# A change to a kernel

A Trainium2 kernel in raw Bass. Each change is traced through the code before it is run; then its result is given, and at the end why.

## The kernel

This version passes the check below.

~~~python
from contextlib import ExitStack
import numpy as np
import concourse.bass as bass
from concourse import mybir
P = 128
B = 2048
D = 128
NF = 27
DENSE = 26
QUAD = 32
SPG = P // QUAD
GROUPS = P // SPG
TILES = B // P
BT = 4
NB = TILES // BT
SB = BT * P
ONEHOT = [1, 5, 8, 12, 13, 14, 21, 24]
GATHERED = [f for f in range(26) if f not in ONEHOT]
NG = len(GATHERED)
NO = len(ONEHOT)
OH_ROWS = 1000
OH_K = 8
OH_P = OH_ROWS // OH_K
OH_SPLIT = 112
TCH = 4
TF = (NG + TCH - 1) // TCH
GC = 4
CG = GROUPS // GC
GS = 2
IDB = 3
IR, IW = 3, 172
NS = 3
ND = 1 + NO - NS
COLUMN_OF = GATHERED + ONEHOT[NO - 1:] + ONEHOT[NO - NS:NO - 1] + [DENSE] + ONEHOT[:NO - NS]
NPAIR = NF * (NF - 1) // 2
HALF = (NF - 1) // 2
TOP = NF - HALF
PITCH = NF + HALF
ZK = 3
ZP = NPAIR // ZK
H1, H2 = 512, 256
M1, M2 = H1 // P, H2 // P
F32 = mybir.dt.float32
F32R = mybir.dt.float32r
I32 = mybir.dt.int32
ALU = mybir.AluOpType
ACT = mybir.ActivationFunctionType
JOBS = [(b, 0, SB) for b in range(NB - 1)] + [(NB - 1, 0, 2 * P), (NB - 1, 2 * P, 3 * P)]
TAIL_JOB = (NB - 1, SB - P, SB)
def pair_order():
    return [(g, (g + k) % NF) for g in range(NF) for k in range(1, HALF + 1)]
def top1_row_order():
    first = {}
    for i in range(NF):
        for j in range(i + 1, NF):
            first[(i, j)] = len(first)
    rows = []
    for a, b in pair_order():
        i, j = sorted((COLUMN_OF[a], COLUMN_OF[b]))
        rows.append(first[(i, j)])
    return rows + list(range(NPAIR, NPAIR + D))
def tile_steps(t):
    b, u = divmod(t, BT)
    last = b == NB - 1
    T = [("T", t, c) for c in range(TF)]
    G = [("G", t, c) for c in range(GC)]
    Z = [("Z", t - 1)]
    PL = [("P", t + 1)] if t + 1 < TILES else []
    O = [("O", b + 1, m) for m in range(NO)]
    def L(job):
        return [("L", job, 1, m) for m in range(M1)] + [("L", job, 2, m) for m in range(M2)] + [("L", job, 3, 0)]
    J = L(b - 1) if b else []
    N, E = L(NB - 1), L(NB)
    if t == 0:
        A = [("O", 0, m) for m in range(NO - 1)]
        S = [("S", m) for m in range(NO - 1)]
        return (S[0:4] + A[0:1] + S[4:5] + A[1:2] + S[5:6] + T[0:1] + A[2:3] + S[6:7] + T[1:2] + A[3:4] + T[2:3]
                + A[4:5] + T[3:4] + A[5:6] + T[4:5] + A[6:7] + [("P", 0)] + O[0:1] + G[0:1] + PL + G[1:2] + O[1:2] + G[2:4])
    if t == TILES - 1:
        return T[0:1] + N[4:5] + T[1:2] + N[5:6] + T[2:3] + Z + T[3:4] + N[6:7] + T[4:5] + G + E[0:4]
    if last and u == 0:
        return T[0:2] + J[0:0] + T[2:4] + Z + T[4:5] + J[0:2] + G[0:1] + PL + G[1:2] + J[2:3] + G[2:4]
    if last and u == 1:
        return T[0:2] + J[3:4] + T[2:3] + Z + T[3:5] + J[4:5] + G[0:1] + PL + G[1:2] + J[5:6] + G[2:4]
    if last:
        return T[0:2] + J[6:7] + T[2:3] + Z + T[3:5] + N[0:2] + G[0:1] + PL + G[1:2] + N[2:4] + G[2:4]
    if u == 0:
        return T[0:2] + O[0:1] + T[2:3] + Z + T[3:4] + J[0:1] + T[4:5] + O[1:2] + J[1:2] + G[0:1] + PL + G[1:4]
    if u == 1 and b == 0:
        return T[0:2] + O[2:3] + T[2:3] + Z + T[3:4] + O[3:4] + T[4:5] + G[0:1] + PL + G[1:4]
    if u == 1:
        return T[0:2] + J[2:3] + T[2:3] + O[2:3] + T[3:4] + J[3:4] + T[4:5] + Z + O[3:4] + G[0:1] + PL + G[1:4]
    if u == 2:
        return T[0:2] + J[4:5] + T[2:4] + Z + O[4:5] + T[4:5] + G[0:1] + PL + G[1:2] + O[5:6] + G[2:4]
    return T[0:2] + J[5:6] + T[2:4] + Z + O[6:7] + T[4:5] + J[6:7] + O[7:8] + G[0:1] + PL + G[1:4]
def beside(step):
    return step[0] == "L" and step[1] >= NB - 2 and step[3] % 2 == 1
END = [("Z", TILES - 1), ("L", NB, 2, 0), ("L", NB, 2, 1), ("L", NB, 3, 0)]
TAIL = [("L", 1, m) for m in range(M1)] + [("L", 2, m) for m in range(M2)] + [("L", 3, 0)]
def bank_uses():
    steps = [s for t in range(TILES) for s in tile_steps(t) if s[0] in "ZL"] + END
    return [s for s in steps if not beside(s)], [s for s in steps if beside(s)]
BACK_INDEX, PROD_INDEX = [{s: i for i, s in enumerate(uses)} for uses in bank_uses()]
def onehots_of(t):
    return [s for s in tile_steps(t) if s[0] == "O" and s[1] > 0]
def ahead_of(t):
    if t + 1 == TILES or not onehots_of(t + 1):
        return 0, 0, 0, 0
    steps = [s for s in tile_steps(t) if s[0] in "GO"]
    return (0, 6, 0, 0) if steps[-3][0] == "O" else (2, 1, 2, 1)
def order_of(b, m):
    return NO * b + m - (b > 0)
NP = NO * NB - 1
def build(nc, dense_t, ids, ids_t, w1, b1, w2, b2, w3, out, tables):
    with ExitStack() as ctx:
        def sb(name, shape, dt=F32):
            return ctx.enter_context(nc.sbuf_tensor(name, shape, dt))
        def psum(name, shape):
            return ctx.enter_context(nc.psum_tensor(name, shape, F32))
        def sem(name):
            return ctx.enter_context(nc.semaphore(name))
        ct = sb("ct", [P, 2, GROUPS, SPG, QUAD])
        gat = sb("gat", [P, GS, NG, D])
        idx = sb("idx", [P, TILES, 26], I32)
        idb = sb("idb", [P, IDB, IR, IW + 1], I32)
        tab_hi = sb("tab_hi", [P, NO, OH_K, D], F32R)
        tab_lo = sb("tab_lo", [P, NO, OH_K, D], F32R)
        ring = sb("ring", [P, OH_K, IR * IW], F32R)
        oh = sb("oh", [P, 2, ND, SB])
        oh_last = sb("oh_last", [P, NS, SB])
        rowid_i = sb("rowid_i", [P, OH_K], I32)
        rowid = sb("rowid", [P, OH_K])
        ident = sb("ident", [P, P])
        z1 = sb("z1", [P, GROUPS, NF])
        z2 = sb("z2", [P, NF, PITCH])
        zc = sb("zc", [P, NPAIR])
        zt = sb("zt", [P, ZK, SB])
        w1z = sb("w1z", [P, ZK, H1])
        w1d = sb("w1d", [P, H1])
        w2s = sb("w2s", [P, M1, H2])
        w3s = sb("w3s", [P, M2])
        b1s = sb("b1s", [P, M1])
        b2s = sb("b2s", [P, M2])
        h1 = sb("h1", [P, M1, SB])
        h2 = sb("h2", [P, M2, SB])
        front = psum("front", [P, 2, TCH, P])
        prod = psum("prod", [P, SB])
        gram = psum("gram", [P, 4, SB])
        back = psum("back", [P, SB])
        tail_banks = [front[:, i, :, :].rearrange("p f s -> p (f s)") for i in range(2)]
        tail_banks += [gram[:, i, :] for i in range(4)]
        tail_banks += [front[:, 0, 1:TCH, :].rearrange("p f s -> p (f s)")]
        ids_in = sem("ids_in")
        id_rows_in = sem("id_rows_in")
        rows_ready = sem("rows_ready")
        spread = sem("spread")
        spread_copied = sem("spread_copied")
        ids_rest_in = sem("ids_rest_in")
        dense_in = [sem(f"dense_in{i}") for i in range(2)]
        gathered = [[sem(f"gathered{i}_{c}") for c in range(TF)] for i in range(GS)]
        idb_in = [sem(f"idb_in{i}") for i in range(IDB)]
        table_in = [sem(f"table_in{m}") for m in range(NO)]
        weights_in = sem("weights_in")
        rowid_made = sem("rowid_made")
        ident_zeroed = sem("ident_zeroed")
        ident_ready = sem("ident_ready")
        rowid_ready = sem("rowid_ready")
        pads_ready = sem("pads_ready")
        hi_ready = sem("hi_ready")
        lo_ready = sem("lo_ready")
        transposed = sem("transposed")
        front_free = sem("front_free")
        built = sem("built")
        used = sem("used")
        prod_free = sem("prod_free")
        placed = sem("placed")
        gram_done = sem("gram_done")
        gram_act = sem("gram_act")
        gram_dve = sem("gram_dve")
        z1_turned = sem("z1_turned")
        z2_wrapped = sem("z2_wrapped")
        pairs_ready = sem("pairs_ready")
        back_done = sem("back_done")
        back_free = sem("back_free")
        beside_done = sem("beside_done")
        tail_done = sem("tail_done")
        tail_free = sem("tail_free")
        y_ready = sem("y_ready")
        y_out = sem("y_out")
        def fill_columns(c):
            return range(c * TCH, min((c + 1) * TCH, NG))
        def extra(t, c):
            return 1 if t < BT and c == TF - 1 else 0
        def extra_rows(t):
            return oh_last[:, 0, t * D:(t + 1) * D]
        def gathers_landed(t, c):
            return sum(len(fill_columns(c)) + extra(i, c) for i in range(t % GS, t + 1, GS))
        def raw_table(m):
            if m < 2:
                return gat[0:OH_P, GS - 1, m * OH_K:(m + 1) * OH_K, :].rearrange("p i d -> p (i d)")
            if m < 5:
                return oh[0:OH_P, 1, 2 * (m - 2):2 * (m - 1), :].rearrange("p e s -> p (e s)")
            if m < 7:
                return h1[0:OH_P, 2 * (m - 5):2 * (m - 4), :].rearrange("p m s -> p (m s)")
            return zt[0:OH_P, 0:2, :].rearrange("p k s -> p (k s)")
        id_rows = idb[0:NO, 0, :, :].rearrange("p r c -> p (r c)")[:, 0:SB]
        id_rows_f = tab_lo[0:NO, NO - 1, 0:BT, :].rearrange("p k s -> p (k s)")
        pick_row = tab_hi[0:NO, NO - 1, :, :]
        ids_homes = [h2[:, 0, :], h2[:, 1, :], zt[:, 2, :]]
        def spread_ids(m):
            return gram[:, m % 4, :]
        def gram_bank(n):
            return gram[:, n % 4, 0:CG * 2 * NF].rearrange("p (i f) -> p i f", f=2 * NF)
        def products_home(b, m):
            return oh[:, b % 2, 1 + m, :] if m < NO - NS else oh_last[:, (m + 1 - (NO - NS)) % NS, :]
        yrow = h1[0:1, 0, :]
        block = ctx.enter_context(nc.Block())
        @block.sync
        def _(sp):
            def load_idb(n):
                b, m = divmod(n + 1, NO)
                if n >= NO - 1 + IDB:
                    sp.wait_ge(built, OH_K * (n - IDB + 1))
                src = ids_t[m:m + 1, b * IR * IW:(b + 1) * IR * IW].rearrange("a (r c) -> a r c", r=IR)
                sp.dma_start(idb[:, n % IDB, :, 0:IW], src.to_broadcast([P, IR, IW])).then_inc(idb_in[n % IDB], 16)
            def load_dense(b):
                sp.dma_start(oh[:, b % 2, 0, :], dense_t[:, b * SB:(b + 1) * SB]).then_inc(dense_in[b % 2], 16)
            def store(job, columns):
                b, lo, hi = columns
                sp.wait_ge(y_ready, job + 1)
                sp.dma_start(out[b * SB + lo:b * SB + hi, :].rearrange("s a -> a s"), yrow[0:1, lo:hi]
                             ).then_inc(y_out, 16)
            sp.dma_start(idx[:, 0, :], ids[:, 0:26]).then_inc(ids_in, 16)
            sp.dma_start(id_rows, ids_t[:, 0:SB]).then_inc(id_rows_in, 16)
            for m in range(NO):
                src = tables[ONEHOT[m]].rearrange("(p k) d -> p (k d)", k=OH_K)
                for lo, hi in ((0, OH_SPLIT), (OH_SPLIT, OH_P)):
                    sp.dma_start(raw_table(m)[lo:hi, :], src[lo:hi, :]).then_inc(table_in[m], 16)
                if m == 1:
                    sp.dma_start(idx[:, 1:TILES, :], ids[:, 26:].rearrange("p (t f) -> p t f", f=26)
                                 ).then_inc(ids_rest_in, 16)
            sp.wait_ge(rows_ready, 2)
            for n in range(NO - 1, NO - 1 + IDB):
                load_idb(n)
            load_dense(0)
            sp.dma_start(w1z[0:ZP, :, :], w1[0:NPAIR, :].rearrange("(k p) n -> p k n", p=ZP)).then_inc(weights_in, 16)
            sp.dma_start(w1d[:, :], w1[NPAIR:NPAIR + D, :]).then_inc(weights_in, 16)
            sp.dma_start(w2s[:, :, :], w2.rearrange("(k p) n -> p k n", p=P)).then_inc(weights_in, 16)
            with nc.allow_non_contiguous_dma(reason="small vectors, one element per partition"):
                sp.dma_start(w3s[:, :], w3.rearrange("(k p) n -> p (k n)", p=P)).then_inc(weights_in, 16)
                sp.dma_start(b1s[:, :], b1.rearrange("(k p) -> p k", p=P)).then_inc(weights_in, 16)
                sp.dma_start(b2s[:, :], b2.rearrange("(k p) -> p k", p=P)).then_inc(weights_in, 16)
            sp.wait_ge(lo_ready, NO)
            load_dense(1)
            for b in range(NB):
                for m in range(NO):
                    if order_of(b + 1, m) + IDB < NP:
                        load_idb(order_of(b + 1, m) + IDB)
                    if m == 2 and 2 <= b + 1 < NB:
                        sp.wait_ge(back_done, BACK_INDEX[("L", b - 1, 1, M1 - 1)] + 1)
                        sp.wait_ge(placed, BT * b)
                        load_dense(b + 1)
                if b > 0:
                    store(b - 1, JOBS[b - 1])
            for job in range(NB - 1, len(JOBS)):
                store(job, JOBS[job])
            store(len(JOBS), TAIL_JOB)
            sp.wait_ge(y_out, 16 * (len(JOBS) + 1))
        @block.gpsimd
        def _(pool):
            def gather(t):
                if t == GS - 1:
                    pool.wait_ge(lo_ready, 2)
                    pool.nop(nofuse=True)
                if t >= GS:
                    pool.wait_ge(transposed, TF * (t - GS + 1))
                    pool.nop(nofuse=True)
                for c in range(TF):
                    for i in fill_columns(c):
                        f = GATHERED[i]
                        nc.gpsimd.indirect_dma_start(
                            out=gat[:, t % GS, i, :], out_offset=None, in_=tables[f][:, :],
                            in_offset=bass.IndirectOffsetOnAxis(ap=idx[:, t, f:f + 1], axis=0),
                        ).then_inc(gathered[t % GS][c], 16)
                if t < BT:
                    f = ONEHOT[NO - 1]
                    nc.gpsimd.indirect_dma_start(
                        out=extra_rows(t), out_offset=None, in_=tables[f][:, :],
                        in_offset=bass.IndirectOffsetOnAxis(ap=idx[:, t, f:f + 1], axis=0),
                    ).then_inc(gathered[t % GS][TF - 1], 16)
            nc.gpsimd.iota(rowid_i[:, :], pattern=[[1, OH_K]], base=0, channel_multiplier=OH_K).then_inc(rowid_made, 1)
            nc.gpsimd.memset(ident[:, :], 0.0).then_inc(ident_zeroed, 1)
            pool.wait_ge(ident_zeroed, 1)
            nc.gpsimd.affine_select(out=ident[:, :], in_=ident[:, :], compare_op=ALU.not_equal, fill=1.0, base=0,
                                    pattern=[[-1, P]], channel_multiplier=1).then_inc(ident_ready, 1)
            nc.gpsimd.memset(ct[:, :, :, :, NF:QUAD], 0.0).then_inc(pads_ready, 1)
            pool.wait_ge(ids_in, 16)
            pool.nop(nofuse=True)
            gather(0)
            pool.wait_ge(ids_rest_in, 16)
            pool.nop(nofuse=True)
            for t in range(1, TILES):
                gather(t)
        @block.tensor
        def _(pe):
            def transpose_fill(t, c):
                cols = fill_columns(c)
                pe.wait_ge(gathered[t % GS][c], 16 * gathers_landed(t, c))
                if TF * t + c >= 2:
                    pe.wait_ge(front_free, TF * t + c - 1)
                for n, col in enumerate(cols):
                    ins = nc.tensor.transpose(front[:, (TF * t + c) % 2, n, :], gat[:, t % GS, col, :], ident[:, :])
                if extra(t, c):
                    ins = nc.tensor.transpose(front[:, (TF * t + c) % 2, len(cols), :], extra_rows(t), ident[:, :])
                ins.then_inc(transposed, 1)
            def onehot_products(b, m):
                n = order_of(b, m)
                if n == 0:
                    pe.wait_ge(hi_ready, 1)
                    for k in range(OH_K):
                        pe.wait_ge(built, k + 1)
                        nc.tensor.matmul(prod[:, :], tab_hi[0:OH_P, m, k, :], ring[0:OH_P, k, 0:SB],
                                         start=(k == 0), stop=False)
                    pe.wait_ge(lo_ready, 1)
                    for k in range(OH_K):
                        nc.tensor.matmul(prod[:, :], tab_lo[0:OH_P, m, k, :], ring[0:OH_P, k, 0:SB],
                                         start=False, stop=(k == OH_K - 1)).then_inc(used, 1)
                    return
                if b == 0 or (b, m) == (1, NO - 1):
                    pe.wait_ge(hi_ready, m + 1)
                    pe.wait_ge(lo_ready, m + 1)
                if n > 0:
                    pe.wait_ge(prod_free, n)
                for k in range(OH_K):
                    pe.wait_ge(built, OH_K * n + k + 1)
                    nc.tensor.matmul(prod[:, :], tab_hi[0:OH_P, m, k, :], ring[0:OH_P, k, 0:SB],
                                     start=(k == 0), stop=False)
                    nc.tensor.matmul(prod[:, :], tab_lo[0:OH_P, m, k, :], ring[0:OH_P, k, 0:SB],
                                     start=False, stop=(k == OH_K - 1)).then_inc(used, 1)
            def spread_field(m):
                if m == 0:
                    pe.wait_ge(rows_ready, 2)
                if m >= 4:
                    pe.wait_ge(spread_copied, m - 3)
                nc.tensor.matmul(spread_ids(m), pick_row[:, m, :], id_rows_f, start=True, stop=True).then_inc(spread, 1)
            def gram_chunk(t, c):
                n = GC * t + c
                if n < 4:
                    pe.wait_ge(spread_copied, NO - 1)
                if c == 0:
                    pe.wait_ge(front_free, TF * (t + 1))
                    pe.wait_ge(placed, t + 1)
                    if t == 0:
                        pe.wait_ge(pads_ready, 1)
                if n >= 4:
                    pe.wait_ge(gram_act, n - 3)
                    pe.wait_ge(gram_dve, n - 3)
                for i in range(CG):
                    for h in range(2):
                        two = ct[:, t % 2, c * CG + i, 2 * h:2 * h + 2, :]
                        ins = nc.tensor.matmul(gram_bank(n)[64 * h:64 * (h + 1), i, :].rearrange("p (j f) -> p j f", j=2),
                                               two.rearrange("p j f -> p (j f)"), two[:, :, 0:NF], start=True, stop=True)
                ins.then_inc(gram_done, 1)
            def bank_clear(step):
                if step in PROD_INDEX:
                    pe.wait_ge(prod_free, NP + PROD_INDEX[step])
                elif BACK_INDEX[step] > 0:
                    pe.wait_ge(back_free, BACK_INDEX[step])
            def inputs_ready(job, n):
                if n == 1:
                    b, _, hi = JOBS[job]
                    pe.wait_ge(back_free, BACK_INDEX[("Z", BT * b + hi // P - 1)] + 1)
                    return
                for m in range((M1, M2)[n - 2]):
                    step = ("L", job, n - 1, m)
                    if step in PROD_INDEX:
                        pe.wait_ge(prod_free, NP + PROD_INDEX[step] + 1)
                    else:
                        pe.wait_ge(back_free, BACK_INDEX[step] + 1)
            def turn_pairs(t):
                pe.wait_ge(pairs_ready, t + 1)
                bank_clear(("Z", t))
                for k in range(ZK):
                    ins = nc.tensor.transpose(back[0:ZP, k * P:(k + 1) * P], zc[:, k * ZP:(k + 1) * ZP], ident[:, :])
                ins.then_inc(back_done, 1)
            def layer_block(bank, columns, n, m):
                b, lo, hi = columns
                units = slice(m * P, (m + 1) * P)
                dst = bank[:, 0:hi - lo]
                if n == 1:
                    nc.tensor.matmul(dst, w1d[:, units], oh[:, b % 2, 0, lo:hi], start=True, stop=False)
                    for k in range(ZK):
                        ins = nc.tensor.matmul(dst, w1z[0:ZP, k, units], zt[0:ZP, k, lo:hi],
                                               start=False, stop=(k == ZK - 1))
                elif n == 2:
                    for k in range(M1):
                        ins = nc.tensor.matmul(dst, w2s[:, k, units], h1[:, k, lo:hi], start=(k == 0), stop=(k == M1 - 1))
                else:
                    for k in range(M2):
                        for j in range((hi - lo) // P):
                            ins = nc.tensor.matmul(bank[QUAD * j:QUAD * j + 1, 0:P], w3s[:, k:k + 1],
                                                   h2[:, k, lo + j * P:lo + (j + 1) * P],
                                                   start=(k == 0), stop=(k == M2 - 1))
                return ins
            def layer_step(job, n, m):
                if (job, n, m) == (0, 1, 0):
                    pe.wait_ge(weights_in, 16 * 6)
                bank_clear(("L", job, n, m))
                if m == 0:
                    inputs_ready(job, n)
                if beside(("L", job, n, m)):
                    layer_block(prod, JOBS[job], n, m).then_inc(beside_done, 1)
                else:
                    layer_block(back, JOBS[job], n, m).then_inc(back_done, 1)
            pe.wait_ge(ident_ready, 1)
            for t in range(TILES):
                for kind, *q in tile_steps(t):
                    if kind == "T":
                        transpose_fill(*q)
                    elif kind == "S":
                        spread_field(*q)
                    elif kind == "O":
                        onehot_products(*q)
                    elif kind == "G":
                        gram_chunk(*q)
                    elif kind == "Z":
                        turn_pairs(*q)
                    elif kind == "L":
                        layer_step(*q)
            turn_pairs(TILES - 1)
            layer_step(NB, 2, 0)
            layer_step(NB, 2, 1)
            pe.wait_ge(back_free, BACK_INDEX[("Z", TILES - 1)] + 1)
            for i, (_, n, m) in enumerate(TAIL):
                if (n, m) == (2, 0):
                    layer_step(NB, 3, 0)
                if n > 1:
                    pe.wait_ge(tail_free, M1 if n == 2 else M1 + M2)
                layer_block(tail_banks[i], TAIL_JOB, n, m).then_inc(tail_done, 1)
        @block.scalar
        def _(act):
            def split_high(m):
                act.wait_ge(table_in[m], 32)
                nc.scalar.copy(tab_hi[0:OH_P, m, :, :].rearrange("p k d -> p (k d)"), raw_table(m)).then_inc(hi_ready, 1)
            def copy_products(b, m):
                n = order_of(b, m)
                act.wait_ge(used, OH_K * (n + 1))
                if (b, m) == (1, 0):
                    act.wait_ge(lo_ready, NO - 1)
                if b > 0 and m == NO - NS:
                    act.wait_ge(placed, BT * b)
                nc.scalar.copy(products_home(b, m), prod[:, :]).then_inc(prod_free, 1)
            def place_columns(t):
                b, u = divmod(t, BT)
                if u == 0:
                    act.wait_ge(prod_free, order_of(b + 1, 0))
                    act.wait_ge(dense_in[b % 2], 16 * (b // 2 + 1))
                if t >= 2:
                    act.wait_ge(gram_done, GC * (t - 1))
                src = oh[:, b % 2, :, u * P:(u + 1) * P].rearrange("p e (j g) -> p e j g", j=SPG)
                nc.scalar.copy(ct[:, t % 2, :, :, NG + NS:NF].rearrange("p g j e -> p e j g"), src)
                first = 1 if b == 0 else 0
                src = oh_last[:, first:NS, u * P:(u + 1) * P].rearrange("p e (j g) -> p e j g", j=SPG)
                nc.scalar.copy(ct[:, t % 2, :, :, NG + first:NG + NS].rearrange("p g j e -> p e j g"), src
                               ).then_inc(placed, 1)
            def copy_fill(t, c):
                act.wait_ge(transposed, TF * t + c + 1)
                cols = fill_columns(c)
                n = len(cols) + extra(t, c)
                src = front[:, (TF * t + c) % 2, 0:n, :].rearrange("p f (j g) -> p f j g", j=SPG)
                nc.scalar.copy(ct[:, t % 2, :, :, cols.start:cols.start + n].rearrange("p g j f -> p f j g"), src
                               ).then_inc(front_free, 1)
            def copy_gram(t, c):
                act.wait_ge(gram_done, GC * t + c + 1)
                if c == 0 and t > 0:
                    act.wait_ge(z1_turned, t)
                for j in (0, 1):
                    ins = nc.scalar.copy(z1[QUAD * j:QUAD * (j + 1), c * CG:(c + 1) * CG, :],
                                         gram_bank(GC * t + c)[QUAD * j:QUAD * (j + 1), :, NF * (j % 2):NF * (j % 2 + 1)])
                ins.then_inc(gram_act, 1)
            def copy_pairs(t):
                u = t % BT
                if t == 0:
                    act.wait_ge(lo_ready, NO)
                act.wait_ge(back_done, BACK_INDEX[("Z", t)] + 1)
                nc.scalar.copy(zt[0:ZP, :, u * P:(u + 1) * P], back[0:ZP, 0:ZK * P].rearrange("p (k s) -> p k s", k=ZK)
                               ).then_inc(back_free, 1)
            def finish_block(bank, columns, job, n, m, free):
                _, lo, hi = columns
                if n < 3:
                    h, bias = ((h1, b1s), (h2, b2s))[n - 1]
                    if (n, m) == (1, 0) and 0 < job < NB:
                        act.wait_ge(y_out, 16 * job)
                    nc.scalar.activation(h[:, m, lo:hi], bank[:, 0:hi - lo], ACT.Relu, bias=bias[:, m:m + 1]
                                         ).then_inc(free, 1)
                else:
                    for j in range((hi - lo) // P):
                        ins = nc.scalar.copy(yrow[0:1, lo + j * P:lo + (j + 1) * P], bank[QUAD * j:QUAD * j + 1, 0:P])
                    ins.then_inc(y_ready, 1)
                    if free is not tail_free:
                        act.wait_ge(y_ready, job + 1)
                        act.nop(nofuse=True).then_inc(free, 1)
            def finish_step(job, n, m):
                if (job, n, m) == (0, 1, 0):
                    act.wait_ge(weights_in, 16 * 6)
                if beside(("L", job, n, m)):
                    act.wait_ge(beside_done, PROD_INDEX[("L", job, n, m)] + 1)
                    finish_block(prod, JOBS[job], job, n, m, prod_free)
                else:
                    act.wait_ge(back_done, BACK_INDEX[("L", job, n, m)] + 1)
                    finish_block(back, JOBS[job], job, n, m, back_free)
            def copy_spread(m):
                act.wait_ge(spread, m + 1)
                if m >= 3:
                    act.wait_ge(built, OH_K * (m - 2))
                nc.scalar.copy(ids_homes[m % 3], spread_ids(m)).then_inc(spread_copied, 1)
            for m in range(3):
                copy_spread(m)
            split_high(0)
            split_high(1)
            for t in range(TILES):
                for kind, *q in tile_steps(t):
                    if kind == "T":
                        copy_fill(*q)
                    elif kind == "O":
                        if q[0] == 0 and q[1] + 2 < NO - 1:
                            split_high(q[1] + 2)
                        copy_products(*q)
                        if q[0] == 0 and q[1] + 3 < NO - 1:
                            copy_spread(q[1] + 3)
                        if tuple(q) == (0, NO - 2):
                            split_high(NO - 1)
                    elif kind == "P":
                        place_columns(*q)
                    elif kind == "G":
                        copy_gram(*q)
                    elif kind == "Z":
                        copy_pairs(*q)
                    elif kind == "L":
                        finish_step(*q)
            copy_pairs(TILES - 1)
            finish_step(NB, 2, 0)
            finish_step(NB, 2, 1)
            for i, (_, n, m) in enumerate(TAIL):
                if (n, m) == (2, 0):
                    finish_step(NB, 3, 0)
                act.wait_ge(tail_done, i + 1)
                finish_block(tail_banks[i], TAIL_JOB, len(JOBS), n, m, tail_free)
        @block.vector
        def _(dve):
            def split_low(m):
                dve.wait_ge(hi_ready, m + 1)
                nc.vector.tensor_sub(tab_lo[0:OH_P, m, :, :].rearrange("p k d -> p (k d)"), raw_table(m),
                                     tab_hi[0:OH_P, m, :, :].rearrange("p k d -> p (k d)")).then_inc(lo_ready, 1)
            def build_chunk(b, m, k):
                n = order_of(b, m)
                if b == 0:
                    if k == 0:
                        dve.wait_ge(spread_copied, m + 1)
                    if n > 0:
                        dve.wait_ge(used, OH_K * (n - 1) + k + 1)
                    nc.vector.tensor_scalar(ring[0:OH_P, k, 0:SB], ids_homes[m % 3][0:OH_P, :], rowid[0:OH_P, k:k + 1], None,
                                            ALU.is_equal).then_inc(built, 1)
                    return
                if k == 0:
                    dve.wait_ge(idb_in[n % IDB], 16 * ((n - (NO - 1)) // IDB + 1))
                dve.wait_ge(used, OH_K * (n - 1) + k + 1)
                nc.vector.tensor_scalar(ring[0:OH_P, k, :], idb[0:OH_P, n % IDB, :, 0:IW], rowid[0:OH_P, k:k + 1], None,
                                        ALU.is_equal).then_inc(built, 1)
            def copy_gram(t, c):
                dve.wait_ge(gram_done, GC * t + c + 1)
                if c == 0 and t > 0:
                    dve.wait_ge(z1_turned, t)
                for j in (2, 3):
                    ins = nc.vector.tensor_copy(z1[QUAD * j:QUAD * (j + 1), c * CG:(c + 1) * CG, :],
                                                gram_bank(GC * t + c)[QUAD * j:QUAD * (j + 1), :, NF * (j % 2):NF * (j % 2 + 1)])
                ins.then_inc(gram_dve, 1)
            def pick_pairs(t):
                dve.wait_ge(gram_act, GC * (t + 1))
                dve.wait_ge(gram_dve, GC * (t + 1))
                if t > 0:
                    dve.wait_ge(pairs_ready, t)
                nc.vector.transpose(z2[:, :, 0:QUAD], z1[:, :, :].rearrange("p g f -> p f g")).then_inc(z1_turned, 1)
                dve.wait_ge(z1_turned, t + 1)
                nc.vector.tensor_copy(z2[:, TOP:NF, NF:PITCH], z2[:, TOP:NF, 0:HALF]).then_inc(z2_wrapped, 1)
                if t > 0:
                    dve.wait_ge(back_done, BACK_INDEX[("Z", t - 1)] + 1)
                nc.vector.tensor_copy(zc[:, 0:TOP * HALF].rearrange("p (g k) -> p g k", k=HALF), windows(z2, 0, TOP))
                dve.wait_ge(z2_wrapped, t + 1)
                nc.vector.tensor_copy(zc[:, TOP * HALF:NPAIR].rearrange("p (g k) -> p g k", k=HALF),
                                      windows(z2, TOP, HALF)).then_inc(pairs_ready, 1)
            dve.wait_ge(rowid_made, 1)
            nc.vector.tensor_copy(rowid[:, :], rowid_i[:, :]).then_inc(rowid_ready, 1)
            dve.wait_ge(rowid_ready, 1)
            dve.wait_ge(ident_ready, 1)
            nc.vector.tensor_copy(pick_row, ident[0:NO, 0:NO].unsqueeze(2).to_broadcast([NO, NO, P])).then_inc(rows_ready, 1)
            dve.wait_ge(id_rows_in, 16)
            nc.vector.tensor_copy(id_rows_f, id_rows).then_inc(rows_ready, 1)
            def build(field, lo, hi):
                _, b, m = field
                for k in range(lo, hi):
                    build_chunk(b, m, k)
            build(("O", 0, 0), 0, OH_K)
            split_low(0)
            for m in range(1, NO - 1):
                split_low(m)
                build(("O", 0, m), 0, OH_K)
            made = 0
            for t in range(TILES):
                fields = onehots_of(t)
                if t > 0 and not (t % BT == 0 and fields):
                    pick_pairs(t - 1)
                if fields:
                    build(fields[0], made, OH_K)
                if t > 0 and t % BT == 0 and fields:
                    pick_pairs(t - 1)
                if t == 0:
                    split_low(NO - 1)
                for field in fields[1:]:
                    build(field, 0, OH_K)
                made = 0
                for c in range(GC):
                    copy_gram(t, c)
                    if ahead_of(t)[c]:
                        build(onehots_of(t + 1)[0], made, made + ahead_of(t)[c])
                    made += ahead_of(t)[c]
            pick_pairs(TILES - 1)
def windows(z2, row, n):
    flat = z2[:, :, :].rearrange("p g f -> p (g f)")
    start = row * PITCH + row + 1
    rows = flat[:, start:start + (n - 1) * (PITCH + 1) + HALF]
    return bass.AP(tensor=rows.tensor, offset=rows.offset, ap=[list(rows.ap[0]), [PITCH + 1, n], [1, HALF]])
def kernel(**inputs):
    import concourse.bacc as bacc
    from concourse.bass_utils import run_bass_kernel_spmd as run
    nc = bacc.Bacc("TRN2", target_bir_lowering=False, num_devices=1)
    laid = {
        "dense_t": np.asarray(inputs["r_dense_x"]).T,
        "ids": np.asarray(inputs["ids"]).reshape(TILES, P, 26).transpose(1, 0, 2).reshape(P, TILES * 26),
        "ids_t": np.pad(np.asarray(inputs["ids"]).T[ONEHOT].reshape(NO, NB, SB), ((0, 0), (0, 0), (0, IR * IW - SB))
                        ).reshape(NO, NB * IR * IW),
        "w1": np.asarray(inputs["W_top1"])[top1_row_order()],
        "b1": inputs["b_top1"],
        "w2": inputs["W_top2"],
        "b2": inputs["b_top2"],
        "w3": inputs["W_top3"],
    }
    for f in range(26):
        laid[f"tbl_{f}"] = inputs[f"tbl_{f}"]
    arrays, aps = {}, {}
    for name, a in laid.items():
        a = np.ascontiguousarray(a)
        arrays["in_" + name] = a
        aps[name] = nc.dram_tensor("in_" + name, a.shape, mybir.dt.from_np(a.dtype), kind="ExternalInput").ap()
    out = nc.dram_tensor("out_y", (B, 1), F32, kind="ExternalOutput").ap()
    tables = [aps.pop(f"tbl_{f}") for f in range(26)]
    build(nc, out=out, tables=tables, **aps)
    r = run(nc, [arrays], core_ids=[0])
    return r.results[0]["out_y"]
~~~

## The check

Each version is built for the chip and then run in the instruction-level simulator with its race detector on. The run must end, and the outputs must be finite and agree with the reference within bounds. A version can fail by a data race, a semaphore race, a deadlock, NaN or inf, wrong values, a read of memory that it has not written, or a refusal by the build. The simulator fills memory that was never written with NaN and refuses most reads of bytes that still belong to an earlier tile.

## Change 1, to the kernel above

~~~diff
--- before.py
+++ after.py
@@ -14,7 +14,7 @@
 BT = 4
 NB = TILES // BT
 SB = BT * P
-ONEHOT = [1, 5, 8, 12, 13, 14, 21, 24]
+ONEHOT = [1, 5, 8, 12, 13, 14, 21, 24, 25]
 GATHERED = [f for f in range(26) if f not in ONEHOT]
 NG = len(GATHERED)
 NO = len(ONEHOT)
@@ -29,9 +29,11 @@
 GS = 2
 IDB = 3
 IR, IW = 3, 172
-NS = 3
+NS = 4
+NX = 2
+NA = NO - NX
 ND = 1 + NO - NS
-COLUMN_OF = GATHERED + ONEHOT[NO - 1:] + ONEHOT[NO - NS:NO - 1] + [DENSE] + ONEHOT[:NO - NS]
+COLUMN_OF = GATHERED + ONEHOT[NA:] + ONEHOT[NO - NS:NA] + [DENSE] + ONEHOT[:NO - NS]
 NPAIR = NF * (NF - 1) // 2
 HALF = (NF - 1) // 2
 TOP = NF - HALF
@@ -72,8 +74,8 @@
     J = L(b - 1) if b else []
     N, E = L(NB - 1), L(NB)
     if t == 0:
-        A = [("O", 0, m) for m in range(NO - 1)]
-        S = [("S", m) for m in range(NO - 1)]
+        A = [("O", 0, m) for m in range(NA)]
+        S = [("S", m) for m in range(NA)]
         return (S[0:4] + A[0:1] + S[4:5] + A[1:2] + S[5:6] + T[0:1] + A[2:3] + S[6:7] + T[1:2] + A[3:4] + T[2:3]
                 + A[4:5] + T[3:4] + A[5:6] + T[4:5] + A[6:7] + [("P", 0)] + O[0:1] + G[0:1] + PL + G[1:2] + O[1:2] + G[2:4])
     if t == TILES - 1:
@@ -92,7 +94,7 @@
         return T[0:2] + J[2:3] + T[2:3] + O[2:3] + T[3:4] + J[3:4] + T[4:5] + Z + O[3:4] + G[0:1] + PL + G[1:4]
     if u == 2:
         return T[0:2] + J[4:5] + T[2:4] + Z + O[4:5] + T[4:5] + G[0:1] + PL + G[1:2] + O[5:6] + G[2:4]
-    return T[0:2] + J[5:6] + T[2:4] + Z + O[6:7] + T[4:5] + J[6:7] + O[7:8] + G[0:1] + PL + G[1:4]
+    return T[0:2] + J[5:6] + T[2:3] + O[6:7] + T[3:4] + Z + T[4:5] + O[7:8] + J[6:7] + O[8:9] + G[0:1] + PL + G[1:4]
 def beside(step):
     return step[0] == "L" and step[1] >= NB - 2 and step[3] % 2 == 1
 END = [("Z", TILES - 1), ("L", NB, 2, 0), ("L", NB, 2, 1), ("L", NB, 3, 0)]
@@ -109,8 +111,8 @@
     steps = [s for s in tile_steps(t) if s[0] in "GO"]
     return (0, 6, 0, 0) if steps[-3][0] == "O" else (2, 1, 2, 1)
 def order_of(b, m):
-    return NO * b + m - (b > 0)
-NP = NO * NB - 1
+    return NO * b + m - NX * (b > 0)
+NP = NO * NB - NX
 def build(nc, dense_t, ids, ids_t, w1, b1, w2, b2, w3, out, tables):
     with ExitStack() as ctx:
         def sb(name, shape, dt=F32):
@@ -121,7 +123,7 @@
             return ctx.enter_context(nc.semaphore(name))
         ct = sb("ct", [P, 2, GROUPS, SPG, QUAD])
         gat = sb("gat", [P, GS, NG, D])
-        idx = sb("idx", [P, TILES, 26], I32)
+        idx = sb("idx", [P, TILES, NG + NX], I32)
         idb = sb("idb", [P, IDB, IR, IW + 1], I32)
         tab_hi = sb("tab_hi", [P, NO, OH_K, D], F32R)
         tab_lo = sb("tab_lo", [P, NO, OH_K, D], F32R)
@@ -131,9 +133,10 @@
         rowid_i = sb("rowid_i", [P, OH_K], I32)
         rowid = sb("rowid", [P, OH_K])
         ident = sb("ident", [P, P])
-        z1 = sb("z1", [P, GROUPS, NF])
+        z1_flat = sb("z1", [P, GROUPS * NF])
+        z1 = z1_flat[:, :].rearrange("p (g f) -> p g f", f=NF)
+        zc = z1_flat[:, 0:NPAIR]
         z2 = sb("z2", [P, NF, PITCH])
-        zc = sb("zc", [P, NPAIR])
         zt = sb("zt", [P, ZK, SB])
         w1z = sb("w1z", [P, ZK, H1])
         w1d = sb("w1d", [P, H1])
@@ -190,9 +193,9 @@
         def fill_columns(c):
             return range(c * TCH, min((c + 1) * TCH, NG))
         def extra(t, c):
-            return 1 if t < BT and c == TF - 1 else 0
-        def extra_rows(t):
-            return oh_last[:, 0, t * D:(t + 1) * D]
+            return NX if t < BT and c == TF - 1 else 0
+        def extra_rows(t, e):
+            return oh_last[:, e, t * D:(t + 1) * D]
         def gathers_landed(t, c):
             return sum(len(fill_columns(c)) + extra(i, c) for i in range(t % GS, t + 1, GS))
         def raw_table(m):
@@ -200,26 +203,28 @@
                 return gat[0:OH_P, GS - 1, m * OH_K:(m + 1) * OH_K, :].rearrange("p i d -> p (i d)")
             if m < 5:
                 return oh[0:OH_P, 1, 2 * (m - 2):2 * (m - 1), :].rearrange("p e s -> p (e s)")
-            if m < 7:
-                return h1[0:OH_P, 2 * (m - 5):2 * (m - 4), :].rearrange("p m s -> p (m s)")
+            if m < 6:
+                return oh_last[0:OH_P, NX:NX + 2, :].rearrange("p e s -> p (e s)")
+            if m < 8:
+                return h1[0:OH_P, 2 * (m - 6):2 * (m - 5), :].rearrange("p m s -> p (m s)")
             return zt[0:OH_P, 0:2, :].rearrange("p k s -> p (k s)")
-        id_rows = idb[0:NO, 0, :, :].rearrange("p r c -> p (r c)")[:, 0:SB]
-        id_rows_f = tab_lo[0:NO, NO - 1, 0:BT, :].rearrange("p k s -> p (k s)")
-        pick_row = tab_hi[0:NO, NO - 1, :, :]
+        id_rows = idb[0:NA, 0, :, :].rearrange("p r c -> p (r c)")[:, 0:SB]
+        id_rows_f = tab_lo[0:NA, NO - 1, 0:BT, :].rearrange("p k s -> p (k s)")
+        pick_row = tab_hi[0:NA, NO - 1, 0:NA, :]
         ids_homes = [h2[:, 0, :], h2[:, 1, :], zt[:, 2, :]]
         def spread_ids(m):
             return gram[:, m % 4, :]
         def gram_bank(n):
             return gram[:, n % 4, 0:CG * 2 * NF].rearrange("p (i f) -> p i f", f=2 * NF)
         def products_home(b, m):
-            return oh[:, b % 2, 1 + m, :] if m < NO - NS else oh_last[:, (m + 1 - (NO - NS)) % NS, :]
+            return oh[:, b % 2, 1 + m, :] if m < NO - NS else oh_last[:, (m + NX - (NO - NS)) % NS, :]
         yrow = h1[0:1, 0, :]
         block = ctx.enter_context(nc.Block())
         @block.sync
         def _(sp):
             def load_idb(n):
-                b, m = divmod(n + 1, NO)
-                if n >= NO - 1 + IDB:
+                b, m = divmod(n + NX, NO)
+                if n >= NA + IDB:
                     sp.wait_ge(built, OH_K * (n - IDB + 1))
                 src = ids_t[m:m + 1, b * IR * IW:(b + 1) * IR * IW].rearrange("a (r c) -> a r c", r=IR)
                 sp.dma_start(idb[:, n % IDB, :, 0:IW], src.to_broadcast([P, IR, IW])).then_inc(idb_in[n % IDB], 16)
@@ -230,17 +235,17 @@
                 sp.wait_ge(y_ready, job + 1)
                 sp.dma_start(out[b * SB + lo:b * SB + hi, :].rearrange("s a -> a s"), yrow[0:1, lo:hi]
                              ).then_inc(y_out, 16)
-            sp.dma_start(idx[:, 0, :], ids[:, 0:26]).then_inc(ids_in, 16)
-            sp.dma_start(id_rows, ids_t[:, 0:SB]).then_inc(id_rows_in, 16)
+            sp.dma_start(idx[:, 0, :], ids[:, 0:NG + NX]).then_inc(ids_in, 16)
+            sp.dma_start(id_rows, ids_t[0:NA, 0:SB]).then_inc(id_rows_in, 16)
             for m in range(NO):
                 src = tables[ONEHOT[m]].rearrange("(p k) d -> p (k d)", k=OH_K)
                 for lo, hi in ((0, OH_SPLIT), (OH_SPLIT, OH_P)):
                     sp.dma_start(raw_table(m)[lo:hi, :], src[lo:hi, :]).then_inc(table_in[m], 16)
                 if m == 1:
-                    sp.dma_start(idx[:, 1:TILES, :], ids[:, 26:].rearrange("p (t f) -> p t f", f=26)
+                    sp.dma_start(idx[:, 1:TILES, :], ids[:, NG + NX:].rearrange("p (t f) -> p t f", f=NG + NX)
                                  ).then_inc(ids_rest_in, 16)
             sp.wait_ge(rows_ready, 2)
-            for n in range(NO - 1, NO - 1 + IDB):
+            for n in range(NA, NA + IDB):
                 load_idb(n)
             load_dense(0)
             sp.dma_start(w1z[0:ZP, :, :], w1[0:NPAIR, :].rearrange("(k p) n -> p k n", p=ZP)).then_inc(weights_in, 16)
@@ -277,17 +282,16 @@
                     pool.nop(nofuse=True)
                 for c in range(TF):
                     for i in fill_columns(c):
-                        f = GATHERED[i]
                         nc.gpsimd.indirect_dma_start(
-                            out=gat[:, t % GS, i, :], out_offset=None, in_=tables[f][:, :],
-                            in_offset=bass.IndirectOffsetOnAxis(ap=idx[:, t, f:f + 1], axis=0),
+                            out=gat[:, t % GS, i, :], out_offset=None, in_=tables[GATHERED[i]][:, :],
+                            in_offset=bass.IndirectOffsetOnAxis(ap=idx[:, t, i:i + 1], axis=0),
                         ).then_inc(gathered[t % GS][c], 16)
                 if t < BT:
-                    f = ONEHOT[NO - 1]
-                    nc.gpsimd.indirect_dma_start(
-                        out=extra_rows(t), out_offset=None, in_=tables[f][:, :],
-                        in_offset=bass.IndirectOffsetOnAxis(ap=idx[:, t, f:f + 1], axis=0),
-                    ).then_inc(gathered[t % GS][TF - 1], 16)
+                    for e, f in enumerate(ONEHOT[NA:]):
+                        nc.gpsimd.indirect_dma_start(
+                            out=extra_rows(t, e), out_offset=None, in_=tables[f][:, :],
+                            in_offset=bass.IndirectOffsetOnAxis(ap=idx[:, t, NG + e:NG + e + 1], axis=0),
+                        ).then_inc(gathered[t % GS][TF - 1], 16)
             nc.gpsimd.iota(rowid_i[:, :], pattern=[[1, OH_K]], base=0, channel_multiplier=OH_K).then_inc(rowid_made, 1)
             nc.gpsimd.memset(ident[:, :], 0.0).then_inc(ident_zeroed, 1)
             pool.wait_ge(ident_zeroed, 1)
@@ -310,8 +314,8 @@
                     pe.wait_ge(front_free, TF * t + c - 1)
                 for n, col in enumerate(cols):
                     ins = nc.tensor.transpose(front[:, (TF * t + c) % 2, n, :], gat[:, t % GS, col, :], ident[:, :])
-                if extra(t, c):
-                    ins = nc.tensor.transpose(front[:, (TF * t + c) % 2, len(cols), :], extra_rows(t), ident[:, :])
+                for e in range(extra(t, c)):
+                    ins = nc.tensor.transpose(front[:, (TF * t + c) % 2, len(cols) + e, :], extra_rows(t, e), ident[:, :])
                 ins.then_inc(transposed, 1)
             def onehot_products(b, m):
                 n = order_of(b, m)
@@ -326,7 +330,7 @@
                         nc.tensor.matmul(prod[:, :], tab_lo[0:OH_P, m, k, :], ring[0:OH_P, k, 0:SB],
                                          start=False, stop=(k == OH_K - 1)).then_inc(used, 1)
                     return
-                if b == 0 or (b, m) == (1, NO - 1):
+                if b == 0 or (b == 1 and m >= NA):
                     pe.wait_ge(hi_ready, m + 1)
                     pe.wait_ge(lo_ready, m + 1)
                 if n > 0:
@@ -346,7 +350,7 @@
             def gram_chunk(t, c):
                 n = GC * t + c
                 if n < 4:
-                    pe.wait_ge(spread_copied, NO - 1)
+                    pe.wait_ge(spread_copied, NA)
                 if c == 0:
                     pe.wait_ge(front_free, TF * (t + 1))
                     pe.wait_ge(placed, t + 1)
@@ -446,7 +450,7 @@
                 n = order_of(b, m)
                 act.wait_ge(used, OH_K * (n + 1))
                 if (b, m) == (1, 0):
-                    act.wait_ge(lo_ready, NO - 1)
+                    act.wait_ge(lo_ready, 5)
                 if b > 0 and m == NO - NS:
                     act.wait_ge(placed, BT * b)
                 nc.scalar.copy(products_home(b, m), prod[:, :]).then_inc(prod_free, 1)
@@ -459,7 +463,7 @@
                     act.wait_ge(gram_done, GC * (t - 1))
                 src = oh[:, b % 2, :, u * P:(u + 1) * P].rearrange("p e (j g) -> p e j g", j=SPG)
                 nc.scalar.copy(ct[:, t % 2, :, :, NG + NS:NF].rearrange("p g j e -> p e j g"), src)
-                first = 1 if b == 0 else 0
+                first = NX if b == 0 else 0
                 src = oh_last[:, first:NS, u * P:(u + 1) * P].rearrange("p e (j g) -> p e j g", j=SPG)
                 nc.scalar.copy(ct[:, t % 2, :, :, NG + first:NG + NS].rearrange("p g j e -> p e j g"), src
                                ).then_inc(placed, 1)
@@ -523,13 +527,14 @@
                     if kind == "T":
                         copy_fill(*q)
                     elif kind == "O":
-                        if q[0] == 0 and q[1] + 2 < NO - 1:
+                        if q[0] == 0 and q[1] + 2 < NA:
                             split_high(q[1] + 2)
                         copy_products(*q)
-                        if q[0] == 0 and q[1] + 3 < NO - 1:
+                        if q[0] == 0 and q[1] + 3 < NA:
                             copy_spread(q[1] + 3)
-                        if tuple(q) == (0, NO - 2):
-                            split_high(NO - 1)
+                        if tuple(q) == (0, NA - 1):
+                            for m in range(NA, NO):
+                                split_high(m)
                     elif kind == "P":
                         place_columns(*q)
                     elif kind == "G":
@@ -563,7 +568,7 @@
                                             ALU.is_equal).then_inc(built, 1)
                     return
                 if k == 0:
-                    dve.wait_ge(idb_in[n % IDB], 16 * ((n - (NO - 1)) // IDB + 1))
+                    dve.wait_ge(idb_in[n % IDB], 16 * ((n - NA) // IDB + 1))
                 dve.wait_ge(used, OH_K * (n - 1) + k + 1)
                 nc.vector.tensor_scalar(ring[0:OH_P, k, :], idb[0:OH_P, n % IDB, :, 0:IW], rowid[0:OH_P, k:k + 1], None,
                                         ALU.is_equal).then_inc(built, 1)
@@ -593,7 +598,7 @@
             nc.vector.tensor_copy(rowid[:, :], rowid_i[:, :]).then_inc(rowid_ready, 1)
             dve.wait_ge(rowid_ready, 1)
             dve.wait_ge(ident_ready, 1)
-            nc.vector.tensor_copy(pick_row, ident[0:NO, 0:NO].unsqueeze(2).to_broadcast([NO, NO, P])).then_inc(rows_ready, 1)
+            nc.vector.tensor_copy(pick_row, ident[0:NA, 0:NA].unsqueeze(2).to_broadcast([NA, NA, P])).then_inc(rows_ready, 1)
             dve.wait_ge(id_rows_in, 16)
             nc.vector.tensor_copy(id_rows_f, id_rows).then_inc(rows_ready, 1)
             def build(field, lo, hi):
@@ -602,7 +607,7 @@
                     build_chunk(b, m, k)
             build(("O", 0, 0), 0, OH_K)
             split_low(0)
-            for m in range(1, NO - 1):
+            for m in range(1, NA):
                 split_low(m)
                 build(("O", 0, m), 0, OH_K)
             made = 0
@@ -615,7 +620,8 @@
                 if t > 0 and t % BT == 0 and fields:
                     pick_pairs(t - 1)
                 if t == 0:
-                    split_low(NO - 1)
+                    for m in range(NA, NO):
+                        split_low(m)
                 for field in fields[1:]:
                     build(field, 0, OH_K)
                 made = 0
@@ -633,10 +639,10 @@
 def kernel(**inputs):
     import concourse.bacc as bacc
     from concourse.bass_utils import run_bass_kernel_spmd as run
-    nc = bacc.Bacc("TRN2", target_bir_lowering=False, num_devices=1)
+    nc = bacc.Bacc("TRN2", target_bir_lowering=False, num_devices=1, dynamic_dma_scratch_size=8192)
     laid = {
         "dense_t": np.asarray(inputs["r_dense_x"]).T,
-        "ids": np.asarray(inputs["ids"]).reshape(TILES, P, 26).transpose(1, 0, 2).reshape(P, TILES * 26),
+        "ids": np.asarray(inputs["ids"])[:, GATHERED + ONEHOT[NA:]].reshape(TILES, P, NG + NX).transpose(1, 0, 2).reshape(P, -1),
         "ids_t": np.pad(np.asarray(inputs["ids"]).T[ONEHOT].reshape(NO, NB, SB), ((0, 0), (0, 0), (0, IR * IW - SB))
                         ).reshape(NO, NB * IR * IW),
         "w1": np.asarray(inputs["W_top1"])[top1_row_order()],
~~~

### Trace

1. The diff in order:
- `ONEHOT` gains field 25: NO=9, NG=17, TF=5.
- NS=4, NX=2, NA=7, ND=6; `COLUMN_OF` follows.
- `tile_steps`: A and S have NA entries; the u=3 line moves O[6] and Z and adds O[8].
- `order_of` and `NP` subtract NX; NP=34.
- `idx` has 19 columns; `zc` becomes a view of `z1`'s bytes.
- `extra` and `extra_rows` cover two fields, in `oh_last` slots 0 and 1.
- `raw_table(5)` goes to `oh_last[2:4]`, 6 and 7 to `h1`, 8 to `zt`.
- `id_rows`, `id_rows_f`, `pick_row` use NA rows; `products_home` uses NX.
- `load_idb`, the idx loads, gathers, transposes, waits and splits use NA and NX; `lo_ready` at (1,0) becomes 5.
- The DMA scratch is 8192; host ids are reordered.

2. Space, in bytes per partition. ct 32768, gat 17408, idx 1216, idb 6228, both tables 73728, ring 16512, oh 24576, oh_last 8192, rowids 64, ident 512, z1 3456, z2 4320, zt 6144, w1z 6144, w1d 2048, w2s 4096, three small vectors 32, h1 8192, h2 4096. The sum is 219732. The Trainium skill gives 224 KiB = 229376 active; less 8192 this is about 221,000, leaving about 1,300. Rounding the few small tensors to 32 bytes adds under 100. The old total was 212368 against about 208 KiB, consistent with a 16 KiB reservation. Whether the builder objects to a smaller scratch is not printed; each indirect DMA still moves 128 rows.

3. Columns. `COLUMN_OF` is 17 gathered, ONEHOT[7], [8], [5], [6], dense, ONEHOT[0..4]: 27. `products_home` gives m=5 slot 2, m=6 slot 3, m=7 slot 0, m=8 slot 1. Column 17+slot agrees. The last fill has one column plus two extras for t<4: 3 of TCH=4 places, written to ct columns 16, 17, 18. `place_columns` with first=2 writes 19:21, and `NG + NS:NF` is 21:27 with ND=6. Later blocks write 16, then 17:21, then 21:27. Every column has one writer.

4. Gather counts. Chunk 4 of tile 0 lands 1+2=3 DMAs, 48; tile 2 waits for 96 in the same slot's semaphore; tile 4 adds one, 112. The host selects `GATHERED + ONEHOT[NA:]`, so idx column i is gather i and columns 17 and 18 are the extras. Indices agree.

5. Does table 5 in `oh_last[2:4]` get overwritten early? `copy_products(0,5)` writes slot 2 after `used` reaches 48. Those matmuls follow `lo_ready` 6, hence `split_low(5)`, which itself waited for `hi_ready` 6. Slot 3 is written still later. The extra gathers go only to slots 0 and 1. Closed by `pe.wait_ge(lo_ready, m + 1)`.

6. `copy_products(1,0)` now waits `lo_ready` 5. The tables in `oh[:,1,0:6]` are m=2,3,4, all done at 5. Dense load 1 waits 9. Tables 6 and 7 fill `h1[0:4]`, first overwritten in tile 4; ScalarE has by then waited `used` of O(1,8), whose matmuls waited `lo_ready` 9. Table 8 in `zt[0:2]` is guarded by `act.wait_ge(lo_ready, NO)` before `copy_pairs(0)`. Tables 0 and 1 take gat columns 0:16 of 17, guarded by `lo_ready` 2.

7. `pick_row` in `tab_hi` slot 8 is [7,7,128] of 8 chunks; the spread matmul contracts 7 rows with `id_rows_f`, also 7. `split_high(8)` comes after `copy_spread(6)`, which waited `spread` 7. `split_low(8)` follows a build that waited `spread_copied` 7. The last spread reads precede both overwrites.

8. Can a tile's Gram copy overwrite `zc` before TensorE reads it? `copy_gram(t,0)` waits only `z1_turned` t by name, which fires before `zc` is written. On ScalarE, `copy_pairs(t-1)` precedes G(t) in every list and waits `back_done` of Z(t-1). On VectorE the wait is `gram_done` GC*t+1. TensorE issues Z(t-1) before G(t,0) in all lists: t=15 has Z after T[2], the new u=3 line has Z before T[4]. The Trainium skill states that matmuls start and complete in program order, and a transpose is one; thus gram_done implies Z(t-1) finished. That transpose waited `pairs_ready` t, so the VectorE `zc` writes are also past.

9. The opposite direction: `zc` of tile t overwrites `z1` of t. Before the first zc write VectorE waits `z1_turned` t+1, set by the transpose that reads all of `z1`, and that transpose waited both Gram counters at GC*(t+1). The second zc copy follows on the same strict FIFO. `zc` needs 351 of 864 elements. No overlap remains unordered.

10. Moved steps at u=3. Do O(1,7) and O(1,8) overwrite extras still read? ScalarE runs `copy_fill(3,4)`, waiting `transposed` 20, before O[7]; both slots are past their last transpose. O(1,5) in tile 2 waits `placed` 4, reached by P(3), which precedes it. Tile 6 likewise reaches 8. O(1,6), now before T[3], writes only slot 3.

11. Does the order deadlock? Tile 3 on VectorE: pick_pairs(2) (needs G(2) and Z(1), both issued), rest of O6, O7, O8, then Gram copies. TensorE: O6, T3, Z(2), T4, O7, O8, G. Each product's build waits the previous product's `used`; no cross wait. `ahead_of(3)` sees `steps[-3]`=G1, giving (2,1,2,1) for O(2,0), after O8's `used`. In tile 2 it is O5, giving six chunks after G1, and O5 follows G1 on TensorE.

12. Id loads. n=7 maps to divmod(9,9)=(1,0), slot 1, wait 16; n=10 uses the same slot, waits `built` 64 (n=7 done), then 32. Only n=7,8,9 precede `lo_ready` 9, and VectorE reaches `split_low(8)` after n=7. Middle: n=27 waits n=24, O(2,8) in tile 7; store 0 follows, before tile 8 asks `y_out` 16. Last: order_of(3,5)+3=33 <34, n=33=(3,8). `place_columns` at b=3 asks `prod_free` 34=NP, reached in tile 11.

13. Table 25 must have 1000 rows for the `(p k) d` load; the shapes are not printed, so nothing is charged to it.

14. Forecast: no fault found. The riskiest new access is `copy_gram` over the `zc` bytes; VectorE is closed by `dve.wait_ge(gram_done, GC * t + c + 1)` with Z(t-1) issued before G(t,0), ScalarE by the `back_done` wait in `copy_pairs`. Remaining doubt lies in table 25's size and the smaller scratch. The version is expected to pass.

Verdict before the run: it passes the check (chance of passing: 83 in 100).

### Result

The version passed the check.

## Why change 1 passed

A near version failed with a data race:

~~~text
RaceCondition: Single-core race (core 0)
WRITE(ct) without proper synchronization with prior op WRITE(ct) which is Pool instruction #9, but this WRITE is only synchronized with Pool instructions through #4. The current op is SDMA packets on HWDGE queue of SP (qSPDynamicHW) engines 0,1,2,3,4,5,6,7,8,9,10,11,12,13,14,15 (#13 on engine 0).
Prior Instruction I-161 :  PL Memset out=[dt.float32@ct_set+27:[[8192, 128], [32, 256], [1, 5]]] mode=Const constant=0  update:S[pads_ready]++1
[cut]
~~~

From that version to this one:

~~~diff
--- before.py
+++ after.py
@@ -95,5 +95,5 @@
     if u == 2:
         return T[0:2] + J[4:5] + T[2:4] + Z + O[4:5] + T[4:5] + G[0:1] + PL + G[1:2] + O[5:6] + G[2:4]
-    return T[0:2] + J[5:6] + T[2:3] + O[6:7] + T[3:4] + Z + O[7:8] + T[4:5] + J[6:7] + O[8:9] + G[0:1] + PL + G[1:4]
+    return T[0:2] + J[5:6] + T[2:3] + O[6:7] + T[3:4] + Z + T[4:5] + O[7:8] + J[6:7] + O[8:9] + G[0:1] + PL + G[1:4]
 def beside(step):
     return step[0] == "L" and step[1] >= NB - 2 and step[3] % 2 == 1
@@ -205,5 +205,5 @@
                 return oh[0:OH_P, 1, 2 * (m - 2):2 * (m - 1), :].rearrange("p e s -> p (e s)")
             if m < 6:
-                return ct[0:OH_P, 1, 0:OH_K, :, :].rearrange("p g j f -> p (g j f)")
+                return oh_last[0:OH_P, NX:NX + 2, :].rearrange("p e s -> p (e s)")
             if m < 8:
                 return h1[0:OH_P, 2 * (m - 6):2 * (m - 5), :].rearrange("p m s -> p (m s)")
@@ -460,6 +460,4 @@
                     act.wait_ge(prod_free, order_of(b + 1, 0))
                     act.wait_ge(dense_in[b % 2], 16 * (b // 2 + 1))
-                if t == 1:
-                    act.wait_ge(lo_ready, 6)
                 if t >= 2:
                     act.wait_ge(gram_done, GC * (t - 1))
~~~

The easiest place to break is the temporary home of raw table 5. `raw_table(5)` returns `oh_last[0:OH_P, NX:NX + 2, :]`, slots 2 and 3, and SP loads it before its first wait.

The load is safe because nothing writes those slots before it. Pool's extra gathers go to `oh_last[:, e, t * D:(t + 1) * D]` with e in 0 and 1. The first later writer is `copy_products(0, 5)`. It waits for `used` 48, hence for matmuls behind `pe.wait_ge(lo_ready, m + 1)`, so `split_low(5)` has read the table.

The near version staged table 5 in `ct[0:OH_P, 1, 0:OH_K, :, :]`, all 32 columns. Pool's memset writes `ct[:, :, :, :, NF:QUAD]`, columns 27 to 31 of the same bytes. The message names that memset, I-161, and a packet on SP's queue writing `ct`; among SP's loads only table 5 goes there. SP never waits for `pads_ready`.

The near version's `act.wait_ge(lo_ready, 6)` in `place_columns` orders ScalarE's overwrite, not Pool's memset; with the table moved it is not needed.

The rule, no two unordered writes to the same bytes, fits the message; the check names a data race among the failures. The architecture overview of the Trainium skill agrees that engines run in parallel and order only through semaphores.

The trace in hindsight. The forecast was right. Step 5 decided it: it lists every other writer of the staging slots and closes on `lo_ready`.

Two wordings are false; neither changes the result. Step 1, "moves `O[6]` and Z": Z sits between T[3] and T[4] before and after; O[6] and O[7] move. Step 8, "waits only `z1_turned` t": `copy_gram` first waits for `gram_done`, which the step uses later.

The recounts hold, among them 219732 bytes with about 1,300 left, `used` 48, gathers 48, 96 and 112, and NP 34.

Steps 2 and 13 rested on left-out facts, the builder's view of the 8192 scratch and table 25's rows. The pass settles both for the build and simulator; a chip run was not made.

To carry over. When a change stages a DMA load in a buffer with another purpose, list every writer of those bytes, pad memsets on other engines included, and find the wait that orders each against the load.
